# A change to a kernel

A Trainium2 kernel in raw Bass. Each change is traced through the code before it is run; then its result is given, and at the end why.

## The inputs

From the reference program:

~~~python
kernel_name = 'mk_conv_preact_d2_conv_nchw512_25efb1'
~~~

The reference program's inputs, by name, type and shape:

~~~text
x: float32 [2048, 512, 8, 8]
L0_conv_weight: float32 [8, 8, 8]
L0_conv_bias: float32 [8, 8]
L1_conv_conv_w: float32 [512, 32, 3, 3]
L1_conv_bn1_gamma: float32 [512]
L1_conv_bn1_beta: float32 [512]
L1_conv_bn2_gamma: float32 [512]
L1_conv_bn2_beta: float32 [512]
L1_conv_prelu_a: float32 [512]
~~~

## The kernel

This version passes the check below. Parts that the changes do not touch are left out, as marked.

~~~python
from contextlib import ExitStack
import numpy as np
import concourse.bass as bass
from concourse import mybir
ALU = mybir.AluOpType
ACT = mybir.ActivationFunctionType
F32 = mybir.dt.float32
F16 = mybir.dt.float16
BF16 = mybir.dt.bfloat16
I32 = mybir.dt.int32
U16 = mybir.dt.uint16
P = 128
C = 512
S = 64
SIDE = 8
J = C // P
NQ = 4
GC = 16
GROUPS = C // GC
SL = GC * S
FU = NQ * SL
UNIT = NQ * (P // GROUPS)
BANK = 512
PAIRS = GC // 2
HEAD = TAIL = 4
SLOTS = 4
EPS = 1e-5
ST = 6
TAPS = 9
CG = 32
IMG = 16
PACK = 1024.0
WORD = 64.0
OFFSET = float(CG * TAPS)
ROOT = 32.0
BATCH = 4
HELPED = 3
PARTS = 4 * NQ - HELPED
RANKS = 6 * 2 * NQ
SIGNS = ['++++----', '+++--+--', '+-+++--+', '+--++-+-', '+-+-++-+', '++---+++', '+++-+-+-', '++-++-++']
def clifford_terms():
    bits = [0, 1, 2, 4, 3, 5, 6, 7]
    table = np.zeros((8, 8, 8), np.float32)
    for k in range(8):
        for q in range(8):
            table[k, bits.index(bits[k] ^ bits[q]), q] = 1.0 if SIGNS[k][q] == "+" else -1.0
    return table
def two_layer_kernel(nc, x, w0, b0, conv_w, g1, be1, g2, be2, prelu_a, ident_in, quarter_in, clif_in, pick_in, route_in, out):
    N = x.shape[0]
    B = N // UNIT
    T2 = (B // 2) * J
# ... lines 52 to 54 left out
    ob = out.rearrange("(u n m) (g c) h w -> u (m g) n (c h w)", n=NQ, m=4, g=GROUPS)
    y_dram = nc.dram_tensor("y_scratch", [B // 4, 4 * P * FU], F32).ap()
    h_dram = nc.dram_tensor("h_scratch", [B // 4, 2 * P * FU], I32).ap()
    y_unit = y_dram.rearrange("b (p c u f) -> b u p c f", p=P, c=GC, u=4)
    y_four = y_dram.rearrange("b (p q f) -> b q p f", p=P, q=4)
    h_four = h_dram.rearrange("b (p q f) -> b q p f", p=P, q=4)
    y_chan = y_dram.rearrange("b (v m k c f) -> (b v) k c m f", v=2, m=2, k=J, c=P)
    h_chan = h_dram.rearrange("b (v m k c f) -> (b v) k c m f", v=2, m=2, k=J, c=P)
    with ExitStack() as ctx:
        def sb(name, shape, dt=F32):
            return ctx.enter_context(nc.sbuf_tensor(name, shape, dt))
        def sem(name):
            return ctx.enter_context(nc.semaphore(name))
        ring_x = sb("ring_x", [P, SLOTS, FU])
        ring_y = sb("ring_y", [P, 2, FU])
        low = sb("low", [P, 2 * FU + 2 * SLOTS * SL])
        late = sb("late", [P, 2, 2048])
        early = sb("early", [P, GC * P])
        gn = sb("gn", [P, B, 2, NQ])
# ... lines 74 to 128 left out
        bn2_q = sb("bn2_q", [P, GC, 2])
# ... lines 130 to 132 left out
        gnb = sb("gnb", [P, 3, 4, 2, NQ])
# ... lines 134 to 142 left out
        frame = late_16[:, J * TAPS * P:J * TAPS * P + 2 * IMG * S].rearrange("p (k f) -> p k f", k=2)
        prep_y = ring_y[:, :, :].rearrange("p s f -> p (s f)")
        cw = prep_y[:, 0:J * CG * TAPS].rearrange("p (k f) -> p k f", k=J)
        cw_cent = prep_y[:, 2048:2048 + J * CG * TAPS].rearrange("p (k f) -> p k f", k=J)
        cw_sign = prep_y[:, 4096:4096 + J * TAPS * P // 2].bitcast(BF16).rearrange("p (k t f) -> p k t f", k=J, t=TAPS)
        clif = prep_y[0:S, 6912:6912 + 8 * P].rearrange("p (k f) -> p k f", k=8)
        psT = ctx.enter_context(nc.psum_tensor("psT", [P, 2, SL], F32))
        psV = ctx.enter_context(nc.psum_tensor("psV", [P, 2, SL], F32))
        h_acc = [psT[:, 0, :], psT[:, 1, :], psV[:, 0, :], psV[:, 1, :]]
        def y2_slot(s):
            return ring_x[:, s // 2, 2048 * (s % 2):2048 * (s % 2) + 2048]
        def word_slot(s):
            return ring_x[:, 2, 1024 * s:1024 * s + 1024].bitcast(I32)
        def sign_slot(s):
            return ring_x[:, 3, 1024 * s:1024 * s + 1024].bitcast(F16)
        def sign_half(s, e):
            return sign_slot(s).rearrange("p (r e f) -> p e r f", e=2, f=NQ * SIDE)[:, e]
        def y3_slot(s):
            slot = ring_y[:, s, :] if s < 2 else low[:, 0:FU]
            return slot.rearrange("p (c d e n f) -> p c d e n f", c=4, d=2, e=2, n=NQ)
        def h3_slot(s):
            slot = low[:, 3 * FU + 2048 * s:3 * FU + 2048 * (s + 1)] if s < 2 else late[:, 1, :]
            return slot.bitcast(I32)
        def out_slot(s):
            slot = ring_x[:, 2 * s:2 * s + 2, :].rearrange("p s f -> p (s f)") if s < 2 else low[:, FU:3 * FU]
            return slot.rearrange("p (e d n f) -> p e d n f", e=2, d=2, n=NQ)
        def relu_slot(m):
            return late[:, 0, SL * (m % 2):SL * (m % 2 + 1)]
        const_loaded = sem("const_loaded")
        cleared = sem("cleared")
# ... lines 173 to 199 left out
        u_small = sem("u_small")
        y_done = sem("y_done")
        y_last = sem("y_last")
        y_stored = [sem(f"y_stored{s}") for s in range(2)]
        cell = sem("cell")
        pivoted = sem("pivoted")
        bn1_step = sem("bn1_step")
# ... lines 207 to 210 left out
        bn1_routed = sem("bn1_routed")
        y2_loaded = [sem(f"y2_loaded{s}") for s in range(SLOTS)]
        signed = sem("signed")
        packed = sem("packed")
        conv_done = sem("conv_done")
# ... lines 216 to 219 left out
        h_stored = [sem(f"h_stored{s}") for s in range(SLOTS)]
# ... lines 221 to 225 left out
        y3_loaded = [sem(f"y3_loaded{s}") for s in range(3)]
        h3_loaded = [sem(f"h3_loaded{s}") for s in range(3)]
        bn2_scaled = sem("bn2_scaled")
        gn_copied = sem("gn_copied")
        affine_done = sem("affine_done")
        relu_done = sem("relu_done")
        x1_rebuilt = sem("x1_rebuilt")
        x1_helped = sem("x1_helped")
# ... lines 234 to 236 left out
        added = sem("added")
        out_stored = [sem(f"out_stored{s}") for s in range(3)]
        def rounds(eng, body, total, head=HEAD):
            loops = (total - head - TAIL) // SLOTS
            for c in range(head):
                body(0, c)
            with eng.Fori(0, loops) as i:
                for c in range(head, head + SLOTS):
                    body(i, c)
            for c in range(head, head + TAIL):
                body(loops, c)
        def from_round(i, c, n):
            return not (isinstance(i, int) and SLOTS * i + c < n)
        def until(i, c, n):
            return not (isinstance(i, int) and SLOTS * i + c >= n)
        def row(ap, b):
            if isinstance(b, int):
                return ap[b]
            one = ap[bass.ds(b, 1)]
            return one.rearrange("a p f -> (a p) f") if len(one.shape) == 3 else one.rearrange(
                "a p n f -> (a p) n f")
        N_CONST = 16
        SCALES = 8
        CELLS = 8
# ... lines 261 to 263 left out
        def _(sp):
            def load_x(i, c):
                s = c % SLOTS
                sp.dma_start(ring_x[:, s, :].rearrange("p (n f) -> p n f", n=NQ), row(xb, SLOTS * i + c)).then_inc(
                    x_loaded[s], 16)
            load_x(0, 0)
# ... lines 270 to 285 left out
            def store_y(i, c):
                b = SLOTS * i + c
                sp.wait_ge(y_done, 4 * b + 4)
                sp.dma_start(row(y_unit[:, c % SLOTS], i + c // SLOTS), ring_y[:, c % 2, :].rearrange("p (c f) -> p c f", c=GC)).then_inc(
                    y_stored[c % 2], 16)
            def pass1(i, c):
                b = SLOTS * i + c
                if until(i, c, B - 3):
                    if from_round(i, c, 1):
                        sp.wait_ge(evicted, 4 * b)
                    load_x(i, c + 3)
                if from_round(i, c, 2):
                    store_y(i, c - 2)
            rounds(sp, pass1, B)
            def load_y2(i, c):
                s = c % SLOTS
                sp.dma_start(y2_slot(s).rearrange("p (m f) -> p m f", m=2),
                             row(y_chan[:, c % J], i + c // J)).then_inc(y2_loaded[s], 16)
            sp.wait_ge(evicted, 4 * (B - 2))
            sp.wait_ge(y_stored[0], 32)
            sp.wait_ge(y_stored[1], 32)
            for c in range(SLOTS):
                load_y2(0, c)
            loops1 = (B - SLOTS) // SLOTS
            store_y(loops1, SLOTS - 2)
            sp.wait_ge(y_last, NQ)
            sp.dma_start(y_unit[B // 4 - 1, SLOTS - 1], ring_y[:, 1, :].rearrange("p (c f) -> p c f", c=GC)).then_inc(y_stored[1], 16)
            for s in range(2):
                sp.wait_ge(y_stored[s], 16 * (B // 2))
            def store_h(i, c):
                t = SLOTS * i + c
                sp.wait_ge(unpacked, t + 1)
                sp.dma_start(row(h_chan[:, c % J], i + c // J),
                             word_slot(c % SLOTS).rearrange("p (m f) -> p m f", m=2)).then_inc(h_stored[c % SLOTS], 16)
            def pass2(i, c):
                t = SLOTS * i + c
                if until(i, c, T2 - SLOTS):
                    sp.wait_ge(signed, t + 1)
                    load_y2(i, c + SLOTS)
                if from_round(i, c, 3):
                    store_h(i, c - 3)
            rounds(sp, pass2, T2, 2 * HEAD)
            def load_y3(t):
                sp.dma_start(y3_slot(t % 3).rearrange("p c d e n f -> p (c d e n f)"),
                             y_four[t // 4, t % 4]).then_inc(y3_loaded[t % 3], 16)
            def load_h3(t):
                sp.dma_start(h3_slot(t % 3), h_four[t // 4, t % 4]).then_inc(h3_loaded[t % 3], 16)
            for s in range(SLOTS):
                sp.wait_ge(h_stored[s], 32)
            loops2 = (T2 - SLOTS) // SLOTS
            for c in range(1, SLOTS):
                store_h(loops2, c)
                load_y3(c - 1)
                if c < 3:
                    load_h3(c - 1)
            load_h3(2)
            for s in range(SLOTS):
                sp.wait_ge(h_stored[s], 16 * (T2 // SLOTS))
            def store_out(pair, e):
                for d in range(2):
                    sp.dma_start(ob[4 * (pair // 2) + 2 * d + e][:, :, 512 * (pair % 2):512 * (pair % 2) + 512],
                                 out_slot(pair % 3)[:, e, d]).then_inc(out_stored[pair % 3], 16)
            def pass3(t):
                if t >= 2:
                    sp.wait_ge(added, 4 * (t // 2 * 2))
                    store_out(t // 2 - 1, t % 2)
                if t + 3 < T3:
                    sp.wait_ge(affine_done, 4 * t + 4)
                    load_h3(t + 3)
                    sp.wait_ge(x1_rebuilt, PARTS * (t + 1))
                    load_y3(t + 3)
            for t in range(T3):
                pass3(t)
            sp.wait_ge(added, 4 * T3)
            for e in range(2):
                store_out(T3 // 2 - 1, e)
            for s in range(3):
                sp.wait_ge(out_stored[s], 64 * ((T3 // 2 + 2 - s) // 3))
        @block.gpsimd
        def _(pool):
# ... lines 366 to 389 left out
                pool.tensor_tensor(split[:, k, 5, :], rest[:, 1, :], unit_ones[:, :], ALU.mult).then_inc(x_scaled, 1)
            def normalise_z(i, c, j):
                b, s = SLOTS * i + c, c % SLOTS
                if j == 0:
                    pool.wait_ge(u_small, b + 1)
                    if from_round(i, c, 2):
                        pool.wait_ge(y_stored[c % 2], 16 * (2 * i + c // 2))
                    pool.sem_inc(y_begun)
                pool.tensor_scalar(
                    ring_y[:, c % 2, :].rearrange("p (r n s) -> p n r s", r=GC, n=NQ)[:, j],
                    ring_z[:, c % 2, SL * j:SL * (j + 1)].rearrange("p (r s) -> p r s", r=GC),
                    u_r[:, s, j:j + 1], u_nm[:, s, j:j + 1], ALU.mult, ALU.add).then_inc(y_done, 1)
            def u_scale(i, c):
                b, s = SLOTS * i + c, c % SLOTS
                kept = gn[:, b, :, :] if isinstance(b, int) else gn[:, bass.ds(b, 1), :, :].rearrange(
                    "p a m n -> p (a m) n")
                pool.wait_ge(z_agged, 4 * b + 4)
                pool.tensor_tensor(u_ve[:, c % 2, :], z_agg[:, s, :, 1], eps[:, :], ALU.add).then_inc(u_ve_done, 1)
                pool.tensor_scalar(u_neg[:, c % 2, :], z_agg[:, s, :, 0], -1.0, None, ALU.mult).then_inc(u_ve_done, 1)
                pool.tensor_copy(kept[:, 0, :], z_agg[:, s, :, 0])
                pool.wait_ge(u_ve_done, 2 * b + 1)
                pool.tensor_tensor(u_r[:, s, :], u_ve[:, c % 2, :], minus_half[:, 0:NQ], ALU.pow).then_inc(u_r_done, 1)
                pool.wait_ge(u_r_done, b + 1)
                pool.wait_ge(u_ve_done, 2 * b + 2)
                pool.tensor_tensor(u_nm[:, s, :], u_neg[:, c % 2, :], u_r[:, s, :], ALU.mult)
                pool.tensor_tensor(u_r2[:, s, :], u_r[:, s, :], u_r[:, s, :], ALU.mult)
                pool.tensor_tensor(kept[:, 1, :], u_ve[:, c % 2, :], u_r[:, s, :], ALU.mult).then_inc(u_small, 1)
            def wide(ap):
                return ap.unsqueeze(2).to_broadcast([P, NQ, GC])
# ... lines 419 to 442 left out
            def pass1(i, c):
                if until(i, c, B - 1):
                    x_scale(i, c + 1)
                if from_round(i, c, 2):
                    cells(i, c - 2)
                if from_round(i, c, 1):
                    u_scale(i, c - 1)
                    for j in range(NQ):
                        normalise_z(i, c - 1, j)
# ... lines 452 to 464 left out
        def _(act):
            act.wait_ge(const_loaded, 16 * N_CONST)
            act.wait_ge(cleared, 1)
            for g in range(P // CG):
                rows = slice(CG * g, CG * g + CG)
                act.activation(cw_sign[rows, :, :, rows],
                               cw[rows, :, :].rearrange("p k (i t) -> p k t i", t=TAPS), ACT.Sign).then_inc(cw_signed, 1)
            act.wait_ge(w_centred, J)
            for k in range(J):
                act.activation(cw_cent[:, k, :], cw_cent[:, k, :], ACT.Abs,
                               accum_out=wabs[:, k:k + 1]).then_inc(w_abs_done, 1)
            def copy_turned(i, c, n):
                step = 4 * (SLOTS * i + c) + n
                act.wait_ge(turned, step + 1)
                if from_round(i, c, 1) or n >= SLOTS:
                    act.wait_ge(mixed, step - 3)
                act.activation(ring_gT[:, n % SLOTS, :], psT[:, n % 2, :], ACT.Copy).then_inc(gT_done, 1)
            def x_mean(i, c, j):
                s = c % SLOTS
                if j == 0:
                    act.wait_ge(x_loaded[s], 16 * (i + c // SLOTS + 1))
                act.activation(ring_g[:, 2 * (j % 2), :], ring_x[:, s, SL * j:SL * (j + 1)], ACT.Copy,
                               scale=-1.0 / (SL * ROOT), accum_out=x_ms[:, s, 0, j:j + 1]).then_inc(x_meaned, 1)
            def x_square(i, c, j):
                s = c % SLOTS
                act.wait_ge(x_meaned, 4 * (SLOTS * i + c) + j + 1)
                act.activation(ring_g[:, 2 * (j % 2) + 1, :], ring_x[:, s, SL * j:SL * (j + 1)], ACT.Square,
                               bias=x_ms[:, s, 0, j:j + 1], scale=1.0 / ROOT,
                               accum_out=x_var[:, s, j:j + 1]).then_inc(x_squared, 1)
            def copy_rank(i, c):
                act.wait_ge(rank_turned, SLOTS * i + c + 1)
                act.activation(rank_lhs[:, c % 2, :], psT[:, 1, 0:P // 2].bitcast(BF16), ACT.Copy).then_inc(
                    rank_done, 1)
# ... lines 498 to 507 left out
            def pass1(i, c):
                for j in range(NQ):
                    ahead = until(i, c, B - 2)
                    if ahead:
                        x_mean(i, c + 2, j)
                    if j == 3 and until(i, c, B - 1):
                        copy_rank(i, c + 1)
                    if j > 0 and ahead:
                        x_square(i, c + 2, j - 1)
                    elif j == 0 and until(i, c, B - 1):
                        x_square(i, c + 1, NQ - 1)
                    if j < 2 or until(i, c, B - 1):
                        copy_turned(i, c, j + 2)
            rounds(act, pass1, B)
            act.wait_ge(u_small, B)
            act.wait_ge(y_stored[1], 16 * (B // 2 - 1))
            for j in range(NQ):
                act.activation(ring_y[:, 1, :].rearrange("p (r n s) -> p n r s", r=GC, n=NQ)[:, j],
                               ring_z[:, 1, SL * j:SL * (j + 1)].rearrange("p (r s) -> p r s", r=GC), ACT.Identity,
                               bias=u_nm[:, SLOTS - 1, j:j + 1], scale=u_r[:, SLOTS - 1, j:j + 1]).then_inc(y_last, 1)
            def take_sign(i, c):
                t, s = SLOTS * i + c, c % SLOTS
                act.wait_ge(y2_loaded[s], 16 * (i + c // SLOTS + 1))
                if from_round(i, c, 2):
                    act.wait_ge(packed, t - 1)
                act.activation(sign_slot(c % 2).rearrange("p (a n b) -> p n a b", a=SIDE, n=2 * IMG),
                               y2_slot(s).rearrange("p (n a b) -> p n a b", n=2 * IMG, a=SIDE),
                               ACT.Sign, bias=bn1_c[:, c % J, 1:2], scale=bn1_c[:, c % J, 0:1]).then_inc(signed, 1)
            def unpack(i, c):
                t, s = SLOTS * i + c, c % SLOTS
                act.wait_ge(conv_done, t + 1)
                if from_round(i, c, SLOTS):
                    act.wait_ge(h_stored[s], 16 * (i + c // SLOTS))
                    act.wait_ge(h_counted, t - 3)
                act.activation(word_slot(s).rearrange("p (n a b) -> p a n b", n=IMG, a=SIDE),
                               h_acc[s].rearrange("p (a n b) -> p a n b", n=IMG, a=SIDE),
                               ACT.Copy, bias=OFFSET * WORD * (PACK + 1.0), scale=WORD).then_inc(unpacked, 1)
            act.wait_ge(bn1_ready, 1)
            def pass2(i, c):
                take_sign(i, c)
                if from_round(i, c, 2):
                    unpack(i, c - 2)
# ... lines 550 to 553 left out
            def relu(t, m):
                ch = 4 * (t % 4) + m
                act.wait_ge(affine_done, 4 * t + m + 1)
                if t > 0 or m > 1:
                    act.wait_ge(combined, 4 * t + m - 1)
                act.activation(relu_slot(m), h_acc[m], ACT.Relu, bias=minus_b2[:, ch:ch + 1],
                               scale=-1.0).then_inc(relu_done, 1)
            def rebuild_x1(t, part):
                u, n, half, g = part // NQ, part % NQ, t % 2, t // 4 % 3
                act.activation(out_slot(t // 2 % 3)[:, u % 2, u // 2, n, 4 * S * half:4 * S * (half + 1)].rearrange(
                                   "p (c f) -> p c f", f=S),
                               y3_slot(t % 3)[:, :, u // 2, u % 2, n], ACT.Identity, bias=gnb[:, g, u, 0, n:n + 1],
                               scale=gnb[:, g, u, 1, n:n + 1]).then_inc(x1_rebuilt, 1)
            act.wait_ge(bn2_scaled, 3)
            def pass3(t):
                pair = t // 2
                act.wait_ge(gn_copied, t // 4 + 1)
                act.wait_ge(y3_loaded[t % 3], 16 * (t // 3 + 1))
                if t % 2 == 0 and pair >= 3:
                    act.wait_ge(out_stored[pair % 3], 64 * (pair // 3))
                for m in range(4):
                    for part in range(max(4 * m, HELPED), 4 * m + 4):
                        rebuild_x1(t, part)
                    relu(t, m)
            for t in range(T3):
                pass3(t)
        @block.vector
        def _(dve):
            steps = [0]
            def step(ins, signal=prep, count=steps):
                count[0] += 1
                ins.then_inc(signal, 1)
                dve.wait_ge(signal, count[0])
# ... lines 587 to 600 left out
            for k in range(J):
                step(dve.bn_stats(wtup[:, k, :], cw[:, k, :]))
                step(dve.bn_aggr(wagg[:, k, :], wtup[:, k, :]))
                dve.tensor_scalar(cw_cent[:, k, :], cw[:, k, :], wagg[:, k, 0:1], None,
                                  ALU.subtract).then_inc(w_centred, 1)
            dve.tensor_scalar(wvar[:, :], wagg[:, :, 1], taken / (taken - 1), None, ALU.mult).then_inc(w_var_done, 1)
            dve.wait_ge(w_rstd_done, 1)
            dve.wait_ge(w_abs_done, J)
# ... lines 609 to 612 left out
            for d in range(2):
                rows = slice(S * d, S * d + S)
                dve.tensor_copy(W0T[rows, rows].rearrange("p (o k) -> p k o", k=8),
                                psV[rows, 1, 0:S].rearrange("p (k o) -> p k o", k=8)).then_inc(w0_ready, 1)
            dve.wait_ge(rows_summed, 1)
            val = rows_f[:, 0, :]
# ... lines 619 to 638 left out
            def evict(i, c, j):
                b, s = SLOTS * i + c, c % SLOTS
                dve.wait_ge(mixed, 4 * b + j + 1)
                if from_round(i, c, 2):
                    dve.wait_ge(y_done, 4 * b + j - 7)
                cols = slice(SL * j, SL * (j + 1))
                dve.scalar_tensor_tensor(out=ring_z[:, c % 2, cols], in0=psV[:, j % 2, :], scalar=x_r[:, s, j:j + 1],
                                         in1=ring_x[:, s, cols], op0=ALU.mult, op1=ALU.add).then_inc(evicted, 1)
            def z_stat(i, c, j, pairs=range(PAIRS)):
                s = c % SLOTS
                if pairs[0] == 0:
                    if j == 0 and from_round(i, c, SLOTS):
                        dve.wait_ge(cell, CELLS * (SLOTS * i + c - 3))
                    dve.wait_ge(evicted, 4 * (SLOTS * i + c) + j + 1)
                for r in pairs:
                    last = dve.bn_stats(z_tup[:, s, j, 2 * r:2 * r + 2, :].rearrange("p h t -> p (h t)"),
                                        ring_z[:, c % 2, SL * j + 2 * S * r:SL * j + 2 * S * (r + 1)].rearrange(
                                            "p (h s) -> p s h", h=2))
                if pairs[-1] == PAIRS - 1:
                    last.then_inc(z_counted, 1)
            def z_aggregate(i, c, j):
                s = c % SLOTS
                dve.bn_aggr(z_agg[:, s, j, :], z_tup[:, s, j, :, :].rearrange("p c t -> p (c t)")).then_inc(z_agged, 1)
            def slice_before(i, c, j, n):
                return (i, c, j - n) if j >= n else (i, c - 1, j - n + NQ)
            def pass1(i, c):
                b = SLOTS * i + c
                for j in range(NQ):
                    counted = j > 1 or from_round(i, c, 1)
                    evict(i, c, j)
                    if counted:
                        dve.wait_ge(z_counted, 4 * b + j - 1)
                    if j > 0 or from_round(i, c, 1):
                        z_stat(*slice_before(i, c, j, 1), range(1))
                    if counted:
                        z_aggregate(*slice_before(i, c, j, 2))
                    if j > 0 or from_round(i, c, 1):
                        z_stat(*slice_before(i, c, j, 1), range(1, PAIRS))
# ... lines 677 to 716 left out
            WIDE = SLOTS * BATCH
            def pack(i, c):
                t = WIDE * i + c
                dve.wait_ge(signed, t + 1)
                if not (isinstance(i, int) and t < 2):
                    dve.wait_ge(conv_done, t - 1)
                dve.scalar_tensor_tensor(out=frame[:, c % 2, :].rearrange("p (r f) -> p r f", f=NQ * SIDE),
                                         in0=sign_half(c % 2, 1), scalar=PACK, in1=sign_half(c % 2, 0),
                                         op0=ALU.mult, op1=ALU.add).then_inc(packed, 1)
            def h_stat(i, c):
                dve.wait_ge(unpacked, WIDE * i + c + 1)
                parts = word_slot(c % SLOTS).bitcast(U16)
                for q in range(4):
                    last = dve.bn_stats(h_tup[:, c % J, c // J, q, :], parts[:, BANK * q:BANK * (q + 1)])
                last.then_inc(h_counted, 1)
            def h_aggregate(k):
                tuples = h_tup[:, k, :, :, :].rearrange("p a q t -> p (a q) t")
                for e in range(2):
                    last = dve.bn_aggr(h_agg[:, k, e, :], tuples[:, :, 3 * e:3 * e + 3])
                last.then_inc(h_agged, 1)
            def h_keep(batch):
                to = h_mv[:, batch] if isinstance(batch, int) else h_mv[:, bass.ds(batch, 1)].rearrange("p a k e m -> p (a k) e m")
                dve.wait_ge(h_agged, J * batch + J)
                dve.tensor_scalar(to, h_agg[:, :, :, :], 1.0, None, ALU.mult).then_inc(h_kept, 1)
            def pass2(i, c, begun=True):
                t = WIDE * i + c
                lag = begun or c >= 3
                if begun and c == 3:
                    dve.wait_ge(h_counted, t - 3)
                if begun and c == 5:
                    dve.wait_ge(h_kept, i)
                pack(i, c)
                if begun and c == 3:
                    for k in range(J):
                        h_aggregate(k)
                if begun and c == 3:
                    dve.wait_ge(h_agged, J * i)
                if lag and c >= 3:
                    h_stat(i, c - 3)
                elif lag:
                    h_stat(i - 1, c - 3 + WIDE)
                if begun and c == 4:
                    h_keep(i - 1)
# ... lines 760 to 765 left out
            for c in range(WIDE - 3, WIDE):
                h_stat(loops - 1, c)
            dve.wait_ge(h_counted, T2)
            for k in range(J):
                h_aggregate(k)
# ... lines 771 to 813 left out
            dve.wait_ge(bn2_routed, 2)
            dve.tensor_scalar(minus_b2[:, :], psT[:, 1, 0:GC], -1.0, None, ALU.mult).then_inc(bn2_scaled, 1)
            dve.tensor_scalar(scale_l[:, :], psT[:, 0, 0:GC], 1.0 / WORD, None, ALU.mult).then_inc(bn2_scaled, 1)
            dve.tensor_scalar(bn2_q[:, :, :].rearrange("p j s -> p s j"), psT[:, :, 0:GC], 1.0, None, ALU.mult).then_inc(
                bn2_scaled, 1)
            dve.wait_ge(bn2_scaled, 3)
            for s in range(SLOTS):
                dve.wait_ge(h_stored[s], 16 * (T2 // SLOTS))
            def copy_gn(b):
                if b >= 3:
                    dve.wait_ge(x1_rebuilt, PARTS * (4 * b - 8))
                dve.tensor_scalar(gnb[:, b % 3, :, :, :], gn[:, 4 * b:4 * b + 4, :, :], 1.0, None, ALU.mult).then_inc(
                    gn_copied, 1)
            def affine(t, m):
                ch = 4 * (t % 4) + m
                if m == 0:
                    dve.wait_ge(y3_loaded[t % 3], 16 * (t // 3 + 1))
                    dve.wait_ge(h3_loaded[t % 3], 16 * (t // 3 + 1))
                if t > 0:
                    dve.wait_ge(added, 4 * t + m - 3)
                parts = h3_slot(t % 3).bitcast(U16).rearrange("p (c d f e) -> p c e d f", c=4, d=2, e=2)
                for e in range(2):
                    scale = scale_l[:, ch:ch + 1] if e == 0 else bn2_q[:, ch, 0:1]
                    last = dve.scalar_tensor_tensor(out=h_acc[m][:, BANK * e:BANK * (e + 1)].rearrange("p (d f) -> p d f", d=2),
                                                    in0=parts[:, m, e], scalar=scale,
                                                    in1=y3_slot(t % 3)[:, m, :, e].rearrange("p d n f -> p d (n f)"),
                                                    op0=ALU.mult, op1=ALU.add)
                last.then_inc(affine_done, 1)
            def help_x1(t, part):
                half, g, pair, u, n = t % 2, t // 4 % 3, t // 2, part // NQ, part % NQ
                if part == 0:
                    dve.wait_ge(gn_copied, t // 4 + 1)
                    if t % 2 == 0 and pair >= 3:
                        dve.wait_ge(out_stored[pair % 3], 64 * (pair // 3))
                dve.tensor_scalar(out_slot(pair % 3)[:, u % 2, u // 2, n, 4 * S * half:4 * S * (half + 1)].rearrange(
                                      "p (c f) -> p c f", f=S),
                                  y3_slot(t % 3)[:, :, u // 2, u % 2, n], gnb[:, g, u, 1, n:n + 1],
                                  gnb[:, g, u, 0, n:n + 1], ALU.mult, ALU.add).then_inc(x1_helped, 1)
            def finish(t, m):
                ch, at = 4 * (t % 4) + m, 4 * (t % 2) + m
                if m == 0:
                    dve.wait_ge(x1_rebuilt, PARTS * (t + 1))
                    dve.wait_ge(x1_helped, HELPED * (t + 1))
                dve.wait_ge(combined, 4 * t + m + 1)
                values = out_slot(t // 2 % 3).rearrange("p e d n f -> p (e d n) f")[:, :, S * at:S * (at + 1)]
                dve.scalar_tensor_tensor(out=values, in0=h_acc[m].rearrange("p (r f) -> p r f", f=S),
                                         scalar=bn2_q[:, ch, 1:2], in1=values,
                                         op0=ALU.add, op1=ALU.add).then_inc(added, 1)
            dve.wait_ge(banks_opened, 1)
            def pass3(t):
                if t % 4 == 0:
                    copy_gn(t // 4)
                for m in range(4):
                    affine(t, m)
                    if m == 3:
                        finish(t, 0)
                    elif t > 0:
                        finish(t - 1, m + 1)
                    if m < HELPED:
                        help_x1(t, m)
            for t in range(T3):
# ... lines 875 to 878 left out
        def _(pe):
            def turn(i, c, j):
                s = c % SLOTS
                step = 4 * (SLOTS * i + c) + j
                if j == 0:
                    pe.wait_ge(x_loaded[s], 16 * (i + c // SLOTS + 1))
                if from_round(i, c, 1) or j >= 2:
                    pe.wait_ge(gT_done, step - 1)
                for r in range(PAIRS):
                    last = pe.transpose(psT[:, j % 2, P * r:P * (r + 1)],
                                        ring_x[:, s, SL * j + P * r:SL * j + P * (r + 1)], ident[:, :])
                last.then_inc(turned, 1)
            def turn_rank(i, c):
                b = SLOTS * i + c
                pe.wait_ge(x_scaled, SCALES * b + SCALES)
                pe.transpose(psT[:, 1, 0:P // 2].bitcast(BF16), split_all[:, c % 2, :], identb[:, :]).then_inc(rank_turned, 1)
            def product(i, c, j):
                step = 4 * (SLOTS * i + c) + j
                if from_round(i, c, 1) or j >= 2:
                    pe.wait_ge(evicted, step - 1)
                for h in range(2):
                    pe.matmul(psV[:, j % 2, BANK * h:BANK * (h + 1)], rank_lhs[:, c % 2, :], rank_rhs[:, j, :],
                              start=True, stop=False)
                    for r in range(4 * h, 4 * h + 4):
                        last = pe.matmul(psV[:, j % 2, P * r:P * (r + 1)], ring_gT[:, j, P * r:P * (r + 1)], W0T[:, :],
                                         start=False, stop=(r % 4 == 3))
                last.then_inc(mixed, 1)
# ... lines 906 to 926 left out
            def pass1(i, c):
                b = SLOTS * i + c
                for j in range(NQ):
                    more = j < 2 or until(i, c, B - 1)
                    pe.wait_ge(gT_done, 4 * b + j + 1)
                    if j == 3 and more:
                        turn_rank(i, c + 1)
                    product(i, c, j)
                    if j == 3 and more:
                        pe.wait_ge(rank_done, b + 2)
                    if more:
                        turn(i, c + j // 2, (j + 2) % NQ)
# ... lines 939 to 948 left out
            def inside(first, count, shift):
                return range(max(first, -shift), min(first + count, SIDE - shift))
            def pass2(i, c):
                t, s = SLOTS * i + c, c % SLOTS
                pe.wait_ge(packed, t + 1)
                if from_round(i, c, SLOTS):
                    pe.wait_ge(unpacked, t - 3)
                rows = frame[:, c % 2, :].rearrange("p (r b) -> p r b", b=SIDE)
                sums = h_acc[s].rearrange("p (r b) -> p r b", b=SIDE)
                for h in range(2):
                    for tap in taps:
                        dy, dx = tap // 3 - 1, tap % 3 - 1
                        a, b = inside(4 * h, 4, dy), inside(0, SIDE, dx)
                        last = pe.matmul(sums[:, IMG * a.start:IMG * a.stop, b.start:b.stop], conv_wT[:, c % J, tap, :],
                                         rows[:, IMG * (a.start + dy):IMG * (a.stop + dy), b.start + dx:b.stop + dx],
                                         start=(tap == taps[0]), stop=(tap == taps[-1]))
                last.then_inc(conv_done, 1)
# ... lines 966 to 975 left out
            def pass3(t):
                for m in range(4):
                    pe.wait_ge(relu_done, 4 * t + m + 1)
                    for e in range(2):
                        last = pe.matmul(h_acc[m][:, BANK * e:BANK * (e + 1)], diag[:, 4 * (t % 4) + m, :],
                                         relu_slot(m)[:, BANK * e:BANK * (e + 1)], start=False, stop=True, skip_group_check=True)
                    last.then_inc(combined, 1)
            for t in range(T3):
                pass3(t)
_NAMES = ["x", "L0_conv_weight", "L0_conv_bias", "L1_conv_conv_w", "L1_conv_bn1_gamma", "L1_conv_bn1_beta",
# ... lines 986 to 990 left out
    for r, part in enumerate((0, 1, 2, 0, 1, 0)):
# ... lines 992 to 998 left out
    group, part = np.arange(GROUPS), np.arange(P)
# ... lines 1000 to 1005 left out
def kernel(**inputs):
    import concourse.bacc as bacc
    from concourse.bass_utils import run_bass_kernel_spmd
    nc = bacc.Bacc("TRN2", target_bir_lowering=False, num_devices=1)
    arrays = {f"in_{n}": np.ascontiguousarray(inputs[n]) for n in _NAMES}
    arrays.update(constants())
    args = [nc.dram_tensor(n, a.shape, mybir.dt.from_np(a.dtype), kind="ExternalInput").ap()
            for n, a in arrays.items()]
    out = nc.dram_tensor("out", inputs["x"].shape, F32, kind="ExternalOutput").ap()
    two_layer_kernel(nc, *args, out)
    r = run_bass_kernel_spmd(nc, [arrays], core_ids=[0])
    return r.results[0]["out"]
~~~

## The check

Each version is built for the chip and then run in the instruction-level simulator with its race detector on. The run must end, and the outputs must be finite and agree with the reference within bounds. A version can fail by a data race, a semaphore race, a deadlock, NaN or inf, wrong values, a read of memory that it has not written, or a refusal by the build. The simulator fills memory that was never written with NaN and refuses most reads of bytes that still belong to an earlier tile.

## Change 1, to the kernel above

~~~diff
--- before.py
+++ after.py
@@ -150,22 +150,36 @@
         psV = ctx.enter_context(nc.psum_tensor("psV", [P, 2, SL], F32))
         h_acc = [psT[:, 0, :], psT[:, 1, :], psV[:, 0, :], psV[:, 1, :]]
         def y2_slot(s):
-            return ring_x[:, s // 2, 2048 * (s % 2):2048 * (s % 2) + 2048]
+            return ring_y[:, s // 2, 2048 * (s % 2):2048 * (s % 2) + 2048]
         def word_slot(s):
-            return ring_x[:, 2, 1024 * s:1024 * s + 1024].bitcast(I32)
+            return low[:, FU + 1024 * s:FU + 1024 * s + 1024].bitcast(I32)
         def sign_slot(s):
-            return ring_x[:, 3, 1024 * s:1024 * s + 1024].bitcast(F16)
+            return low[:, 2 * FU + 1024 * s:2 * FU + 1024 * s + 1024].bitcast(F16)
         def sign_half(s, e):
             return sign_slot(s).rearrange("p (r e f) -> p e r f", e=2, f=NQ * SIDE)[:, e]
+        def y_home(c, last):
+            return ring_x[:, c % SLOTS, :] if last else ring_y[:, c % 2, :]
         def y3_slot(s):
             slot = ring_y[:, s, :] if s < 2 else low[:, 0:FU]
             return slot.rearrange("p (c d e n f) -> p c d e n f", c=4, d=2, e=2, n=NQ)
+        def y3_tile(t):
+            if t < 4:
+                return ring_x[:, :, SL * t:SL * (t + 1)].rearrange("p (d e) (c n f) -> p c d e n f", e=2, c=4, n=NQ)
+            return y3_slot((t - 4) % 3)
+        def four(t):
+            return (t // 4 - 1) % (B // 4)
         def h3_slot(s):
             slot = low[:, 3 * FU + 2048 * s:3 * FU + 2048 * (s + 1)] if s < 2 else late[:, 1, :]
             return slot.bitcast(I32)
         def out_slot(s):
-            slot = ring_x[:, 2 * s:2 * s + 2, :].rearrange("p s f -> p (s f)") if s < 2 else low[:, FU:3 * FU]
-            return slot.rearrange("p (e d n f) -> p e d n f", e=2, d=2, n=NQ)
+            if s == 0:
+                return low[:, FU:3 * FU].rearrange("p (e d n f) -> p e d n f", e=2, d=2, n=NQ)
+            half = ring_x[:, :, 2048 * (s - 1):2048 * s]
+            return half.rearrange("p (e d) (n f) -> p e d n f", e=2, n=NQ)
+        def out_rows(s):
+            if s == 0:
+                return low[:, FU:3 * FU].rearrange("p (r n f) -> p r n f", r=4, n=NQ)
+            return ring_x[:, :, 2048 * (s - 1):2048 * s].rearrange("p r (n f) -> p r n f", n=NQ)
         def relu_slot(m):
             return late[:, 0, SL * (m % 2):SL * (m % 2 + 1)]
         const_loaded = sem("const_loaded")
@@ -286,7 +300,8 @@
             def store_y(i, c):
                 b = SLOTS * i + c
                 sp.wait_ge(y_done, 4 * b + 4)
-                sp.dma_start(row(y_unit[:, c % SLOTS], i + c // SLOTS), ring_y[:, c % 2, :].rearrange("p (c f) -> p c f", c=GC)).then_inc(
+                home = y_home(c, isinstance(b, int) and b >= B - SLOTS)
+                sp.dma_start(row(y_unit[:, c % SLOTS], i + c // SLOTS), home.rearrange("p (c f) -> p c f", c=GC)).then_inc(
                     y_stored[c % 2], 16)
             def pass1(i, c):
                 b = SLOTS * i + c
@@ -297,53 +312,62 @@
                 if from_round(i, c, 2):
                     store_y(i, c - 2)
             rounds(sp, pass1, B)
+            def half_four(i, c):
+                v = i + c // J
+                return (v if v < 2 else B // 2 + v - 4 if v < 4 else v - 2) if isinstance(v, int) else i + (c // J - 2)
             def load_y2(i, c):
                 s = c % SLOTS
                 sp.dma_start(y2_slot(s).rearrange("p (m f) -> p m f", m=2),
-                             row(y_chan[:, c % J], i + c // J)).then_inc(y2_loaded[s], 16)
+                             row(y_chan[:, c % J], half_four(i, c))).then_inc(y2_loaded[s], 16)
             sp.wait_ge(evicted, 4 * (B - 2))
-            sp.wait_ge(y_stored[0], 32)
-            sp.wait_ge(y_stored[1], 32)
+            sp.wait_ge(y_stored[0], 16 * (B // 2 - 2))
+            sp.wait_ge(y_stored[1], 16 * (B // 2 - 2))
             for c in range(SLOTS):
                 load_y2(0, c)
             loops1 = (B - SLOTS) // SLOTS
             store_y(loops1, SLOTS - 2)
             sp.wait_ge(y_last, NQ)
-            sp.dma_start(y_unit[B // 4 - 1, SLOTS - 1], ring_y[:, 1, :].rearrange("p (c f) -> p c f", c=GC)).then_inc(y_stored[1], 16)
-            for s in range(2):
-                sp.wait_ge(y_stored[s], 16 * (B // 2))
+            sp.dma_start(y_unit[B // 4 - 1, SLOTS - 1], ring_x[:, SLOTS - 1, :].rearrange("p (c f) -> p c f", c=GC)).then_inc(y_stored[1], 16)
             def store_h(i, c):
                 t = SLOTS * i + c
                 sp.wait_ge(unpacked, t + 1)
-                sp.dma_start(row(h_chan[:, c % J], i + c // J),
+                sp.dma_start(row(h_chan[:, c % J], half_four(i, c)),
                              word_slot(c % SLOTS).rearrange("p (m f) -> p m f", m=2)).then_inc(h_stored[c % SLOTS], 16)
             def pass2(i, c):
                 t = SLOTS * i + c
                 if until(i, c, T2 - SLOTS):
+                    if not from_round(i, c, 5) and t == 4:
+                        for s in range(2):
+                            sp.wait_ge(y_stored[s], 16 * (B // 2))
                     sp.wait_ge(signed, t + 1)
                     load_y2(i, c + SLOTS)
                 if from_round(i, c, 3):
                     store_h(i, c - 3)
-            rounds(sp, pass2, T2, 2 * HEAD)
+            rounds(sp, pass2, T2, 5 * HEAD)
             def load_y3(t):
-                sp.dma_start(y3_slot(t % 3).rearrange("p c d e n f -> p (c d e n f)"),
-                             y_four[t // 4, t % 4]).then_inc(y3_loaded[t % 3], 16)
+                k = t - 4
+                sp.dma_start(y3_tile(t).rearrange("p c d e n f -> p (c d e n f)"),
+                             y_four[four(t), t % 4]).then_inc(y3_loaded[k % 3], 16)
             def load_h3(t):
-                sp.dma_start(h3_slot(t % 3), h_four[t // 4, t % 4]).then_inc(h3_loaded[t % 3], 16)
+                sp.dma_start(h3_slot(t % 3), h_four[four(t), t % 4]).then_inc(h3_loaded[t % 3], 16)
             for s in range(SLOTS):
-                sp.wait_ge(h_stored[s], 32)
+                sp.wait_ge(h_stored[s], 64)
             loops2 = (T2 - SLOTS) // SLOTS
-            for c in range(1, SLOTS):
-                store_h(loops2, c)
-                load_y3(c - 1)
-                if c < 3:
-                    load_h3(c - 1)
+            load_h3(0)
+            load_h3(1)
+            store_h(loops2, 1)
+            load_y3(6)
+            store_h(loops2, 2)
+            sp.wait_ge(signed, T2)
+            load_y3(4)
+            store_h(loops2, 3)
             load_h3(2)
+            load_y3(5)
             for s in range(SLOTS):
                 sp.wait_ge(h_stored[s], 16 * (T2 // SLOTS))
             def store_out(pair, e):
                 for d in range(2):
-                    sp.dma_start(ob[4 * (pair // 2) + 2 * d + e][:, :, 512 * (pair % 2):512 * (pair % 2) + 512],
+                    sp.dma_start(ob[4 * four(2 * pair) + 2 * d + e][:, :, 512 * (pair % 2):512 * (pair % 2) + 512],
                                  out_slot(pair % 3)[:, e, d]).then_inc(out_stored[pair % 3], 16)
             def pass3(t):
                 if t >= 2:
@@ -352,8 +376,9 @@
                 if t + 3 < T3:
                     sp.wait_ge(affine_done, 4 * t + 4)
                     load_h3(t + 3)
-                    sp.wait_ge(x1_rebuilt, PARTS * (t + 1))
-                    load_y3(t + 3)
+                    if t >= 4:
+                        sp.wait_ge(x1_rebuilt, PARTS * (t + 1))
+                        load_y3(t + 3)
             for t in range(T3):
                 pass3(t)
             sp.wait_ge(added, 4 * T3)
@@ -390,13 +415,14 @@
                 pool.tensor_tensor(split[:, k, 5, :], rest[:, 1, :], unit_ones[:, :], ALU.mult).then_inc(x_scaled, 1)
             def normalise_z(i, c, j):
                 b, s = SLOTS * i + c, c % SLOTS
+                kept = isinstance(b, int) and b >= B - SLOTS
                 if j == 0:
                     pool.wait_ge(u_small, b + 1)
-                    if from_round(i, c, 2):
+                    if from_round(i, c, 2) and not kept:
                         pool.wait_ge(y_stored[c % 2], 16 * (2 * i + c // 2))
                     pool.sem_inc(y_begun)
                 pool.tensor_scalar(
-                    ring_y[:, c % 2, :].rearrange("p (r n s) -> p n r s", r=GC, n=NQ)[:, j],
+                    y_home(c, kept).rearrange("p (r n s) -> p n r s", r=GC, n=NQ)[:, j],
                     ring_z[:, c % 2, SL * j:SL * (j + 1)].rearrange("p (r s) -> p r s", r=GC),
                     u_r[:, s, j:j + 1], u_nm[:, s, j:j + 1], ALU.mult, ALU.add).then_inc(y_done, 1)
             def u_scale(i, c):
@@ -520,9 +546,8 @@
                         copy_turned(i, c, j + 2)
             rounds(act, pass1, B)
             act.wait_ge(u_small, B)
-            act.wait_ge(y_stored[1], 16 * (B // 2 - 1))
             for j in range(NQ):
-                act.activation(ring_y[:, 1, :].rearrange("p (r n s) -> p n r s", r=GC, n=NQ)[:, j],
+                act.activation(ring_x[:, SLOTS - 1, :].rearrange("p (r n s) -> p n r s", r=GC, n=NQ)[:, j],
                                ring_z[:, 1, SL * j:SL * (j + 1)].rearrange("p (r s) -> p r s", r=GC), ACT.Identity,
                                bias=u_nm[:, SLOTS - 1, j:j + 1], scale=u_r[:, SLOTS - 1, j:j + 1]).then_inc(y_last, 1)
             def take_sign(i, c):
@@ -562,13 +587,17 @@
                 u, n, half, g = part // NQ, part % NQ, t % 2, t // 4 % 3
                 act.activation(out_slot(t // 2 % 3)[:, u % 2, u // 2, n, 4 * S * half:4 * S * (half + 1)].rearrange(
                                    "p (c f) -> p c f", f=S),
-                               y3_slot(t % 3)[:, :, u // 2, u % 2, n], ACT.Identity, bias=gnb[:, g, u, 0, n:n + 1],
+                               y3_tile(t)[:, :, u // 2, u % 2, n], ACT.Identity, bias=gnb[:, g, u, 0, n:n + 1],
                                scale=gnb[:, g, u, 1, n:n + 1]).then_inc(x1_rebuilt, 1)
             act.wait_ge(bn2_scaled, 3)
             def pass3(t):
                 pair = t // 2
                 act.wait_ge(gn_copied, t // 4 + 1)
-                act.wait_ge(y3_loaded[t % 3], 16 * (t // 3 + 1))
+                if t >= 4:
+                    act.wait_ge(y3_loaded[(t - 4) % 3], 16 * ((t - 4) // 3 + 1))
+                if t in (2, 4):
+                    act.wait_ge(affine_done, 4 * t)
+                    act.wait_ge(x1_helped, HELPED * t)
                 if t % 2 == 0 and pair >= 3:
                     act.wait_ge(out_stored[pair % 3], 64 * (pair // 3))
                 for m in range(4):
@@ -822,12 +851,13 @@
             def copy_gn(b):
                 if b >= 3:
                     dve.wait_ge(x1_rebuilt, PARTS * (4 * b - 8))
-                dve.tensor_scalar(gnb[:, b % 3, :, :, :], gn[:, 4 * b:4 * b + 4, :, :], 1.0, None, ALU.mult).then_inc(
+                dve.tensor_scalar(gnb[:, b % 3, :, :, :], gn[:, 4 * four(4 * b):4 * four(4 * b) + 4, :, :], 1.0, None, ALU.mult).then_inc(
                     gn_copied, 1)
             def affine(t, m):
                 ch = 4 * (t % 4) + m
                 if m == 0:
-                    dve.wait_ge(y3_loaded[t % 3], 16 * (t // 3 + 1))
+                    if t >= 4:
+                        dve.wait_ge(y3_loaded[(t - 4) % 3], 16 * ((t - 4) // 3 + 1))
                     dve.wait_ge(h3_loaded[t % 3], 16 * (t // 3 + 1))
                 if t > 0:
                     dve.wait_ge(added, 4 * t + m - 3)
@@ -836,18 +866,20 @@
                     scale = scale_l[:, ch:ch + 1] if e == 0 else bn2_q[:, ch, 0:1]
                     last = dve.scalar_tensor_tensor(out=h_acc[m][:, BANK * e:BANK * (e + 1)].rearrange("p (d f) -> p d f", d=2),
                                                     in0=parts[:, m, e], scalar=scale,
-                                                    in1=y3_slot(t % 3)[:, m, :, e].rearrange("p d n f -> p d (n f)"),
+                                                    in1=y3_tile(t)[:, m, :, e].rearrange("p d n f -> p d (n f)"),
                                                     op0=ALU.mult, op1=ALU.add)
                 last.then_inc(affine_done, 1)
             def help_x1(t, part):
                 half, g, pair, u, n = t % 2, t // 4 % 3, t // 2, part // NQ, part % NQ
                 if part == 0:
                     dve.wait_ge(gn_copied, t // 4 + 1)
+                    if t in (2, 4):
+                        dve.wait_ge(x1_rebuilt, PARTS * t)
                     if t % 2 == 0 and pair >= 3:
                         dve.wait_ge(out_stored[pair % 3], 64 * (pair // 3))
                 dve.tensor_scalar(out_slot(pair % 3)[:, u % 2, u // 2, n, 4 * S * half:4 * S * (half + 1)].rearrange(
                                       "p (c f) -> p c f", f=S),
-                                  y3_slot(t % 3)[:, :, u // 2, u % 2, n], gnb[:, g, u, 1, n:n + 1],
+                                  y3_tile(t)[:, :, u // 2, u % 2, n], gnb[:, g, u, 1, n:n + 1],
                                   gnb[:, g, u, 0, n:n + 1], ALU.mult, ALU.add).then_inc(x1_helped, 1)
             def finish(t, m):
                 ch, at = 4 * (t % 4) + m, 4 * (t % 2) + m
@@ -855,8 +887,8 @@
                     dve.wait_ge(x1_rebuilt, PARTS * (t + 1))
                     dve.wait_ge(x1_helped, HELPED * (t + 1))
                 dve.wait_ge(combined, 4 * t + m + 1)
-                values = out_slot(t // 2 % 3).rearrange("p e d n f -> p (e d n) f")[:, :, S * at:S * (at + 1)]
-                dve.scalar_tensor_tensor(out=values, in0=h_acc[m].rearrange("p (r f) -> p r f", f=S),
+                values = out_rows(t // 2 % 3)[:, :, :, S * at:S * (at + 1)]
+                dve.scalar_tensor_tensor(out=values, in0=h_acc[m].rearrange("p (r n f) -> p r n f", r=4, n=NQ),
                                          scalar=bn2_q[:, ch, 1:2], in1=values,
                                          op0=ALU.add, op1=ALU.add).then_inc(added, 1)
             dve.wait_ge(banks_opened, 1)
~~~

### Trace

1. Hunks in order.
- Slot views: `y2_slot` moves to ring_y, `word_slot` to low[FU:2FU], `sign_slot` to low[2FU:2FU+2048]. New are `y_home`, `y3_tile`, `four` and `out_rows`. `out_slot` 0 is low[FU:3FU]; slots 1 and 2 are column halves of ring_x.
- SP `store_y`: the source becomes ring_x for b >= B-4.
- SP pass 2: `half_four` order, y_stored thresholds 16*(B//2-2), the full wait moved to t == 4, head 5*HEAD, and a new y3/h3 preload order.
- `store_out` and SP pass3: `four` indices, and no y3 load for t < 4.
- Pool `normalise_z`: no y_stored wait when kept.
- ACT: the last block goes to ring_x and one y_stored wait is removed. Its pass3 gains waits at t = 2 and 4.
- DVE: `copy_gn`, `affine`, `help_x1` and `finish` follow the new homes.

2. Sizes. FU = 4096, SL = 1024. low has 4*FU = 16384 words. Words end at 2FU, signs at 2FU+2048, h3 slots 0 and 1 fill 3FU to 4FU, and y3 slot 2 fills 0 to FU. No allocation grows.

3. Is the kept test right? In the epilogue i is the int (B-8)/4 and c runs 4..7, so b = B-4..B-1. Pool normalises b-1 = B-5..B-2 and SP stores b-2 = B-6..B-3. Inside the Fori the largest stored block is B-7 and the largest normalised is B-6, so no kept block hides behind a register index. Slot c % 4 gives B-4 to ring_x 0 and B-1 to ring_x 3.

4. Is x still read where y lands? `pool.wait_ge(u_small, b + 1)` follows z_agged, hence all four evicts of b, which wait on mixed and so on the turns. The last `load_x` is for B-1. This closes on u_small.

5. The removed waits. In the passing code, normalising B-4 waited y_stored[0] >= 16*(B/2-2), so the store of B-6 had landed before B-4 was written, and so before its store was issued. For parity 1, B-3 waited likewise on B-5. One DMA per semaphore was in flight. Now `if from_round(i, c, 2) and not kept:` drops both waits.

6. What else orders store B-6 before store B-4? SP issues B-6, B-5, B-4, B-3, each after only `sp.wait_ge(y_done, 4 * b + 4)`. Normalising B-5 waits on y_stored[1] up to B-7. Normalising B-6 waits on y_stored[0] up to B-8. `evict` waits on y_done, not y_stored. Nothing printed waits for B-6's store before B-4's is issued, and the same holds for B-5 and B-3. Both pairs can be in flight together, each pair on one semaphore.

7. Then SP runs `sp.wait_ge(y_stored[0], 16 * (B // 2 - 2))`. Even blocks 0..B-6 number B/2-2, so the value is meant for the stores through B-6. But B-4's store has been issued too, making B/2-1 stores in all. With B-6 holding 10 of its 16 increments and B-4 holding 6 of its own, the count is already met. The Trainium skill's "DMA: Bandwidth & Descriptors" page says that two DMAs in flight sharing one semaphore let the later one's early completions fill the earlier one's count, and that same-queue completion is not FIFO. The wait on y_stored[1] has the same form with B-5 and B-3. Different increments can meet both waits.

8. The consequence: `load_y2(0, c)` next writes ring_y[:, 0] and ring_y[:, 1], the sources of B-6 and B-5. Those reads are not proved finished. The later `16 * (B // 2)` wait at t == 4 covers every store, so it is unambiguous, but it comes after these loads.

9. `half_four`: v = 0, 1, B/2-2, B/2-1, then v-2. In the loop c = 20 gives i+3, matching v = i+5. The load at c+4 gives i+4 and the store at c-3 = 17 gives i+2. The load issued at t == 4 is for tile 8, v = B/2-2, and follows the full y_stored wait. These agree.

10. Words over ring_z slot 1? `unpack` is on ACT, after the y_last reads, through signed, packed and conv_done; DVE's reads closed through u_small. The ring_z layout itself is left out, so only the likely overlap is checked.

11. h preload: four(0) = B/4-1 is made at t = 8..15, the third and fourth store of each slot, and `sp.wait_ge(h_stored[s], 64)` covers four. Each h store waits, through `unpack`, for the slot's previous one, so that semaphore has one DMA in flight. `load_y3(4)` follows signed T2, which frees ring_y.

12. Pass 3: `y3_tile` reads channels 4t..4t+3 of unit 2d+e as (c n f), matching `normalise_z`'s r n s. Pair 1 overwrites y tiles 0 and 1 at t = 2, where ACT waits affine_done 8 and x1_helped 6 and DVE waits x1_rebuilt 26. Pair 2 is alike at t = 4, with 16, 12 and 52.

13. Deadlock at t = 2? affine(1,3) needs added 4, from finish(0,3), and help(1,2) precedes it. ACT finishes rebuilding t = 1 before relu(1,3). DVE's x1_rebuilt 26 is therefore reachable, with no cycle.

14. `finish`: out_rows has r = (e d), n, f with 64-column slices, the order of h_acc. The operand has three free dims on DVE, with in0 alone in PSUM. That is legal.

15. Weighing. Layouts, indices and pass-3 guards hold. The fault is the pair of y_stored waits at 16*(B//2-2): dropping the Pool waits lets two stores share a semaphore while a partial threshold is waited on. It is an ordering fault, met at the wait itself, ahead of the ring_y overwrite that follows from it. Values would probably come out right in a timed run, so a detector that treats one queue's DMAs as ordered would let it through. The forecast is a semaphore race.

Verdict before the run: it fails with a semaphore race (chance of passing: 34 in 100).

### Result

The version was refused by the build.

~~~text
AssertionError: scalar_tensor_tensor: in1 lowers to [[16384, 128], [4096, 4], [512, 4], [1, 64]], which has 3 free dimensions of more than one element; the compiler back end takes at most two besides the partition dimension (contiguous dimensions merge: slice or rearrange the operand so that they do, or issue one scalar_tensor_tensor per outer index) (the compiler back end: "ScalarTensorTensor instruction requires 2D or 3D inputs")
  line 609, in two_layer_kernel: @block.vector
  line 907, in _: pass3(t)
  line 901, in pass3: finish(t, 0)
  line 891, in finish: dve.scalar_tensor_tensor(out=values, in0=h_acc[m].rearrange("p (r n f) -> p r n f", r=4, n=NQ),
~~~

## Trying a fix

The message rejects `in1` in `finish(t, 0)`: 128 partitions, then 4 rows at step 4096, 4 at 512, 64 columns. Those are `out_rows` of a ring_x slot, first reached at t = 2. In slot 0 the row step 2048 is 4*512, so rows and `n` merge; in ring_x 4096 is not, leaving three dimensions. Step 14 wrongly called that legal. The change's new `values` view set it off, and `out=values` has the same shape. Issuing one instruction per row keeps the new homes; `affine` and the other printed operands have two. The fault of steps 5 to 7 stays behind the refusal: B-4 and B-3 are issued before SP's partial waits. Waiting for B//2-1 stores counts both, while B-2 and B-1 are issued afterwards.

~~~diff
--- before.py
+++ after.py
@@ -321,6 +321,6 @@
                              row(y_chan[:, c % J], half_four(i, c))).then_inc(y2_loaded[s], 16)
             sp.wait_ge(evicted, 4 * (B - 2))
-            sp.wait_ge(y_stored[0], 16 * (B // 2 - 2))
-            sp.wait_ge(y_stored[1], 16 * (B // 2 - 2))
+            sp.wait_ge(y_stored[0], 16 * (B // 2 - 1))
+            sp.wait_ge(y_stored[1], 16 * (B // 2 - 1))
             for c in range(SLOTS):
                 load_y2(0, c)
@@ -889,7 +889,10 @@
                 dve.wait_ge(combined, 4 * t + m + 1)
                 values = out_rows(t // 2 % 3)[:, :, :, S * at:S * (at + 1)]
-                dve.scalar_tensor_tensor(out=values, in0=h_acc[m].rearrange("p (r n f) -> p r n f", r=4, n=NQ),
-                                         scalar=bn2_q[:, ch, 1:2], in1=values,
-                                         op0=ALU.add, op1=ALU.add).then_inc(added, 1)
+                sums = h_acc[m].rearrange("p (r n f) -> p r n f", r=4, n=NQ)
+                for r in range(4):
+                    last = dve.scalar_tensor_tensor(out=values[:, r], in0=sums[:, r],
+                                                    scalar=bn2_q[:, ch, 1:2], in1=values[:, r],
+                                                    op0=ALU.add, op1=ALU.add)
+                last.then_inc(added, 1)
             dve.wait_ge(banks_opened, 1)
             def pass3(t):
~~~

Each operand of `finish` now has at most two free dimensions, and `added` still rises once per call, after the fourth row, as `affine` signals after its second half. The raised waits count only stores already issued, so they add no cycle. No space is added. What remains is the moved storage: overlaps of ring_z and the other views of `low` rest on left-out lines, and the build reached no simulation. That risk is moderate. Chance of passing: 73 in 100.

The patched version passed the check.

The pass confirms that four instructions per `finish` satisfy the build, and that the patched version, which was not run on a chip, ends with right values. The patch cures the refusal. The raised `y_stored` waits were not tested alone; they hold the first `load_y2` calls for the stores of B-4 and B-3, whose sources those loads do not overwrite, and so give up that overlap. Slot 0 is split too, although it merges. The try's count of two does not hold for all the other printed operands: those of `evict` have one free dimension, and the `activation` outputs of `take_sign` and `unpack` keep three, in an instruction that the message does not limit.

## Why change 1 failed

The rule is in the message: after merging, a `scalar_tensor_tensor` operand may keep at most two free dimensions of more than one element. Before the change every pair had a contiguous output slot, so `finish` could flatten it with `"p e d n f -> p (e d n) f"` into one dimension of rows and one of columns.

On a chip. The build refuses this version, so no program exists and nothing reaches a chip.

The trace in hindsight. Step 14 failed: "The operand has three free dims on DVE, with in0 alone in PSUM. That is legal." It counted the dimensions of the ring_x slots correctly, then assumed a limit without support, and did not see that slot 0 merges. The printed code gave a warning: the passing `finish` flattened to `"p (e d n) f"`, and the change had to add `out_rows` because the half-column view cannot be flattened so. Step 15's "Layouts, indices and pass-3 guards hold" is true of where the data lies and of the guards, which the patched version keeps, but not of the number of dimensions that `finish` passes. The forecast of a semaphore race did not come about: the build refused the version before any run.

The semaphore fault of steps 5 to 7 was never run by itself. Its count stands: `16 * (B // 2 - 2)` can be met by mixed increments of blocks B-6 and B-4. The patched version does not have it, because its waits count both blocks of each pair, and the stores of B-2 and B-1 are issued after them.

To carry over. When a change moves an instruction's operand from a contiguous slot to a column slice of several rows, write out the step and count of each dimension, merge what is contiguous, and compare the rest with that instruction's limit for every slot, not only slot 0.
